# A change to a kernel

A Trainium2 kernel in raw Bass. Each change is traced through the code before it is run; then its result is given, and at the end why.

## The inputs

From the reference program:

~~~python
kernel_name = 'mk_audio_tower_d2_tok_audfeat1024_r4_413e8f'
~~~

The reference program's inputs, by name, type and shape:

~~~text
x: float32 [8, 128, 256]
L0_tok_W: float32 [256, 128]
L0_tok_b: float32 [256]
L0_attn_Wq: float32 [256, 256]
L0_attn_Wk: float32 [256, 256]
L0_attn_Wv: float32 [256, 256]
L0_attn_Wo: float32 [256, 256]
L0_attn_bo: float32 [256]
L0_ffn_gate_w: float32 [8, 256]
L0_ffn_gate_b: float32 [8]
L0_ffn_w1: float32 [8, 256, 1024]
L0_ffn_b1: float32 [8, 1024]
L0_ffn_w2: float32 [8, 1024, 256]
L0_ffn_b2: float32 [8, 256]
L1_attn_ln_gamma: float32 [256]
L1_attn_ln_beta: float32 [256]
L1_attn_Wq: float32 [256, 256]
L1_attn_bq: float32 [256]
L1_attn_Wk: float32 [256, 256]
L1_attn_bk: float32 [256]
L1_attn_Wv: float32 [256, 256]
L1_attn_bv: float32 [256]
L1_attn_Wo: float32 [256, 256]
L1_attn_bo: float32 [256]
L1_attn_mu: float32 [1, 1, 1, 1]
L1_ffn_weight: float32 [256, 256]
L1_ffn_bias: float32 [256]
~~~

## The kernel

This version passes the check below. Parts that the changes do not touch are left out, as marked.

~~~python
from contextlib import ExitStack
import concourse.bass as bass
from concourse import mybir
F32 = mybir.dt.float32
BF16 = mybir.dt.bfloat16
I32 = mybir.dt.int32
U32 = mybir.dt.uint32
U8 = mybir.dt.uint8
U16 = mybir.dt.uint16
ALU = mybir.AluOpType
ACT = mybir.ActivationFunctionType
AX = mybir.AxisListType.X
P = 128
B, C_IN, T = 8, 128, 256
D, HEADS = 256, 16
# ... lines 16 to 18 left out
TOKENS = TILES * P
# ... lines 20 to 22 left out
TOPK = 2
PAIRS = HEADS // 2
MOE_TILES = (TOKENS * TOPK + EXPERTS * (P - 1)) // P
SLOTS = MOE_TILES * P
# ... lines 27 to 37 left out
EARLY = 6
W1_BUFS = 3
EARLY_TILES, EARLY_BATCHES = 8, 5
PREPARED = 112 * 1024
# ... lines 42 to 47 stand in the diff
def wait(eng, sem, count):
    if not (isinstance(count, int) and count <= 0):
        eng.wait_ge(sem, count)
def stages(batch, first, last):
# ... lines 52 to 59 left out
def tower_kernel(nc, a, out):
    with ExitStack() as ctx:
        def sb(name, shape, dt):
            return ctx.enter_context(nc.sbuf_tensor(name, shape, dt))
# ... lines 64 to 66 left out
        ident = sb("ident", [P, P], F32)
# ... lines 68 to 75 left out
        tok_b = sb("tok_b", [P, D], F32)
        bo0 = sb("bo0", [P, D], F32)
        bv1 = sb("bv1", [P, D], F32)
        bo1 = sb("bo1", [P, D], F32)
# ... lines 80 to 85 stand in the diff
        iota8 = sb("iota8", [P, EXPERTS], F32)
        w8s = sb("w8s", [P, 4], F32)
        iota_t = sb("iota_t", [P, MOE_TILES], F32)
        cand = sb("cand", [P, 1], I32)
# ... lines 90 to 100 left out
        passed = sb("passed", [P, MOE_TILES], BF16)
# ... lines 102 to 119 left out
        tile_e = sb("tile_e", [1, MOE_TILES], I32)
        tile_row = sb("tile_row", [1, MOE_TILES], I32)
        tile_c = sb("tile_c", [1, MOE_TILES], I32)
        tile_ef = sb("tile_ef", [1, MOE_TILES], F32)
        tile_16 = sb("tile_16", [1, MOE_TILES], F32)
# ... lines 125 to 189 left out
        stackq1, stackk1 = [carve([HEADS, T], BF16, 2)], [carve([HEADS, T], BF16, 2)]
# ... lines 191 to 233 left out
        psum = ctx.enter_context(nc.psum_tensor("psum", [P, 8, 512], F32))
# ... lines 235 to 247 left out
        names = """w_tok w_heads w_in settle consts ones_done wT_mm wT_done
# ... lines 249 to 253 left out
            w_exp p_step plan_mm p_const place_step zfill bias_done
            tx_mm xtT_done l1_lo l1_hi reluA reluD l2_mm y_ev
            comb_done n_mv n_eps n_rstd n_stat n_xh n_xT_mm n_xT_done n_q_mm n_k_mm n_v_mm
            n_qh n_kh n_qr n_kr n_qm n_km n_ql n_kl n_v_done n_stkq n_stkk set_done
            s1_mm f1_done s2_mm f2_done prodD n_pv n_oa n_ot1 n_rr n_on n_ot2 n_oT n_wo n_hbo n_h3
# ... lines 259 to 263 left out
        y_st = [sem(f"y_st{u}") for u in range(2)]
        o_out = [sem(f"o_out{u}") for u in range(2)]
        y_in = [sem(f"y_in{u}") for u in range(2)]
        S = {n: sem(n) for n in names}
# ... lines 268 to 299 left out
            for e in experts:
                n = eng.value_load(cnt[0:1, e:e + 1], min_val=0, max_val=TOKENS)
                eng.dma_start(xg[bass.ds(n + e * CAP, P), :], zeros[:]).then_inc(S["zfill"], 16)
        EARLY_VALID, EARLY_GRID, EARLY_READ, EARLY_E, EARLY_STEPS = 1, 5, 8, 9, 11
# ... lines 304 to 309 stand in the diff
        ROUNDER = 1.5 * 2.0 ** 20
        W8_STEPS = 11
        SCALE_STEP = 6
        BACK_STEP = SCALE_STEP + 2
# ... lines 314 to 321 left out
        def quantised(dve, link, x, scale, y, e, t):
            link(dve.tensor_scalar(y, x, scale, FP8_MAX, ALU.mult, ALU.min))
            link(dve.tensor_single_scalar(e, y.bitcast(I32), EXPONENT, op=ALU.bitwise_and))
            link(dve.tensor_scalar(e.bitcast(F32), e.bitcast(F32), 2.0 ** -6, ROUNDER, ALU.max, ALU.mult))
            link(dve.scalar_tensor_tensor(out=t, in0=y, scalar=-FP8_MAX, in1=e.bitcast(F32), op0=ALU.max, op1=ALU.add))
        def moe_tiles(iteration):
            for i in range(-3, MOE_TILES):
                iteration(i, i % 2)
        def has(i):
            return 0 <= i < MOE_TILES
# ... lines 332 to 344 left out
        HALF = HC // 2
        with nc.Block() as block:
            @block.sync
            def _(sp):
# ... lines 349 to 361 left out
                for i, name in enumerate(["L1_attn_Wq", "L1_attn_Wk", "L1_attn_Wv", "L1_attn_Wo"]):
                    sp.dma_start(wraw[:, 4 + i], a[name].rearrange("(j p) i -> p j i", p=P)).then_inc(S["w_in"], 16)
                sp.dma_start(graw[0:EXPERTS, :], a["L0_ffn_gate_w"]).then_inc(S["w_in"], 16)
                sp.dma_start(b1raw[0:EXPERTS, :], a["L0_ffn_b1"]).then_inc(S["w_in"], 16)
                for dst, name in ((bv1, "L1_attn_bv"), (bo1, "L1_attn_bo")):
                    spread_row(dst, name, S["w_in"])
                sp.wait_ge(S["consts"], 15)
                sp.wait_ge(S["set_done"], 1)
                sp.dma_start(xg[TOKENS:TOKENS + P, :], zeros[:]).then_inc(S["zfill"], 16)
                sp.dma_start(stackk[SHIFT_ROW:SHIFT_ROW + 1].rearrange("o u h t -> o (u h t)").rearrange("o (a b) -> o a b", b=P),
                             onesb[0:2 * HEADS * QT, :]).then_inc(S["w_in"], 16)
                with nc.allow_non_contiguous_dma(reason="256 scalars each, one per partition"):
                    sp.dma_start(ffn_b[:], a["L1_ffn_bias"].rearrange("(j p) -> p j", p=P)).then_inc(S["w_in"], 16)
                    for i, name in enumerate(["L1_attn_ln_gamma", "L1_attn_ln_beta", "L1_attn_bq", "L1_attn_bk"]):
                        if i < 2:
                            sp.dma_start(cols[:, i, :], a[name].rearrange("(j p) -> p j", p=P)).then_inc(S["w_in"], 16)
                            continue
                        for j in range(DC):
                            sp.dma_start(cols[:, i, j:j + 1], a[name][j * P:(j + 1) * P].rearrange("(h d o) -> d h o", h=HALVES, o=1)
                                         ).then_inc(S["w_in"], 16)
# ... lines 382 to 386 left out
                def spread(b, u, part, which, done, landed):
                    sp.wait_ge(done, b + 1)
# ... lines 389 to 391 left out
                    stack = (stackq, stackk)[which]
# ... lines 393 to 395 left out
                def iteration(b, u, k):
# ... lines 397 to 402 left out
                    if isinstance(b, int) and b == 1:
                        sp.wait_ge(S["wT_mm"], WT_STEPS)
# ... lines 405 to 429 left out
                def spread(b, u, part, which, done, landed):
                    sp.wait_ge(done, b + 1)
                    if part == 0 and which == 0:
                        settled(sp)
                        wait(sp, S["s2_mm"], PAIRS * (b - 1))
                    stack = (stackq1, stackk1)[which]
                    for slot in (Q_SLOTS, K_SLOTS)[which][part]:
                        sp.dma_start(stack[u][DH * slot:DH * (slot + 1)].rearrange("d h t -> d (h t)"),
                                     n_qkp[which][:, part].rearrange("p j t -> p (j t)")).then_inc(landed, 16)
                def tile(i, u):
                    if i == 2:
                        sp.dma_start(w8, a["L1_ffn_weight"].rearrange("(j p) i -> p j i", p=P)).then_inc(S["w8_in"], 16)
                    if i + 3 == EARLY_TILES:
# ... lines 443 to 446 left out
                    if has(i + 3) and i + 3 >= 1:
                        wait(sp, S["tx_mm"], i + 2)
                        load_tile(sp, i + 3)
                        wait(sp, S["l1_hi"], i + 4 - W1_BUFS)
# ... lines 451 to 453 left out
                    if has(i):
                        sp.wait_ge(S["y_ev"], i + 1)
                        sp.dma_start(yg[i * P:(i + 1) * P, :], yt[:, u]).then_inc(y_st[u], 16)
# ... lines 457 to 460 left out
                    if i == 35:
                        spread(0, 0, 1, 0, S["n_qm"], S["n_stkq"])
                        spread(0, 0, 1, 1, S["n_km"], S["n_stkk"])
                    if i == 36:
# ... lines 465 to 471 stand in the diff
                        spread(b + 1, 1 - u, 1, 0, S["n_qm"], S["n_stkq"])
                        spread(b + 1, 1 - u, 1, 1, S["n_km"], S["n_stkk"])
                        spread(b + 1, 1 - u, 2, 0, S["n_ql"], S["n_stkq"])
                        spread(b + 1, 1 - u, 2, 1, S["n_kl"], S["n_stkk"])
# ... lines 476 to 482 left out
            def _(pool):
                pool.memset(ident[:], 0.0).then_inc(S["consts"], 1)
                pool.wait_ge(S["consts"], 1)
                pool.affine_select(out=ident[:], in_=ident[:], compare_op=ALU.not_equal, fill=1.0, base=0,
                                   pattern=[[-1, P]], channel_multiplier=1).then_inc(S["consts"], 1)
                pool.memset(half_exp[:], -0.5).then_inc(S["consts"], 1)
                pool.memset(identb[:], 0.0).then_inc(S["consts"], 1)
                pool.memset(causal[:], 0.0).then_inc(S["consts"], 1)
                pool.memset(before[:], 0.0).then_inc(S["consts"], 1)
                pool.memset(onesb[:], 1.0).then_inc(S["consts"], 1)
                pool.memset(ones_row[:], 1.0).then_inc(S["consts"], 1)
                pool.memset(run[:], 0.0).then_inc(S["consts"], 1)
                pool.iota(iota8[:], pattern=[[1, EXPERTS]], base=0, channel_multiplier=0,
                          allow_small_or_imprecise_dtypes=True).then_inc(S["consts"], 1)
                pool.iota(iota_t[:], pattern=[[1, MOE_TILES]], base=0, channel_multiplier=0,
                          allow_small_or_imprecise_dtypes=True).then_inc(S["consts"], 1)
                pool.iota(cand[:], pattern=[[1, 1]], base=0, channel_multiplier=1).then_inc(S["consts"], 1)
                pool.wait_ge(S["consts"], 12)
                pool.affine_select(out=before[:], in_=before[:], compare_op=ALU.is_ge, fill=1.0, base=0,
                                   pattern=[[-1, P]], channel_multiplier=1).then_inc(S["consts"], 1)
                pool.affine_select(out=identb[:], in_=identb[:], compare_op=ALU.not_equal, fill=1.0, base=0,
                                   pattern=[[-1, P]], channel_multiplier=1).then_inc(S["consts"], 1)
                pool.affine_select(out=causal[:], in_=causal[:], compare_op=ALU.is_ge, fill=NEG, base=0,
                                   pattern=[[-1, P]], channel_multiplier=1).then_inc(S["consts"], 1)
                pool.memset(zeros[:], 0.0).then_inc(S["set_done"], 1)
                pool.dma_start(gate_b[:], row(a["L0_ffn_gate_b"]).to_broadcast([P, EXPERTS])).then_inc(scat[0], 16)
                pool.dma_start(neg_mu[:], a["L1_attn_mu"].rearrange("a b c d -> (a b) (c d)").to_broadcast([P, 1])
                               ).then_inc(scat[1], 16)
                def norm_scale(b, n, got, s_eps, s_rstd):
                    pool.wait_ge(got, QT * (b + 1))
                    settled(pool)
                    pool.tensor_scalar(veps[:, n, :], mv[:, n, :, 1], LN_EPS, None, ALU.add).then_inc(s_eps, 1)
                    pool.wait_ge(s_eps, b + 1)
                    pool.tensor_tensor(rstd[:, n, :], veps[:, n, :], half_exp[:], ALU.pow).then_inc(s_rstd, 1)
                def iteration(b, u, k):
                    if stages(b - 1, 0, LAST):
                        if isinstance(b, int) and b == 1:
                            pool.wait_ge(S["w_in"], LATE_LOADS)
                        pool.wait_ge(S["xh_done"], QT * b)
                        v = h[:, bass.ds((b - 1) * QT, QT), :]
                        pool.tensor_tensor(v, v, bo0[:].rearrange("p (o d) -> p o d", o=1).to_broadcast([P, QT, D]),
                                           ALU.add).then_inc(S["hbo_done"], 1)
# ... lines 525 to 537 left out
                def scale1(b, n, got, s_eps, s_rstd):
# ... lines 539 to 541 left out
                    pool.tensor_scalar(n_veps[:, n, :], n_mom[:, n, :, 1], scale, shift, ALU.mult, ALU.add).then_inc(s_eps, 1)
                    pool.wait_ge(s_eps, b + 1)
                    pool.tensor_tensor(n_rs[:, n, :], n_veps[:, n, :], half_exp[:], ALU.pow).then_inc(s_rstd, 1)
                def gather(b):
                    done = min(EARLY_TILES + 2 * EXPERTS, MOE_TILES) if b == 0 else min(2 * EXPERTS * (b + 1), MOE_TILES)
                    pool.wait_ge(S["place_step"], PLACE_STEPS)
                    for u in range(2):
                        pool.wait_ge(y_st[u], 16 * ((done + 1 - u) // 2))
                    wait(pool, S["comb_done"], 4 * b)
                    for c in range(TOPK):
                        for q in range(QT):
                            pool.indirect_dma_start(
                                out=n_y[:, c, q, :], out_offset=None, in_=yg[0:done * P, :],
                                in_offset=bass.IndirectOffsetOnAxis(ap=pos[:, c, b * QT + q:b * QT + q + 1], axis=0)
                            ).then_inc(y_in[b % 2], 16)
                def iteration(b, u, k):
                    if stages(b - 1, 0, LAST):
                        pool.wait_ge(S["n_xh"], QT * b)
                        v = h[:, bass.ds((b - 1) * QT, QT), :]
                        pool.tensor_tensor(v, v, bo1[:].rearrange("p (o d) -> p o d", o=1).to_broadcast([P, QT, D]),
                                           ALU.add).then_inc(S["n_hbo"], 1)
                    if stages(b + 3, 4, LAST):
                        gather(b + 3)
                    if stages(b + 2, 0, LAST):
                        scale1(b + 2, 0, S["n_mv"], S["n_eps"], S["n_rstd"])
                    if b == 0:
# ... lines 568 to 573 stand in the diff
                gather(2)
                all_batches(iteration)
            @block.scalar
            def _(act):
                def weight_copy(n):
# ... lines 579 to 584 left out
                    act.activation(w, src, ACT.Copy, scale=DH ** -0.5 if n % 4 == 0 else 1.0).then_inc(S["wT_done"], 1)
                def late_copies():
                    for n in range(4, 8):
                        weight_copy(n)
                    act.wait_ge(S["wT_mm"], WT_STEPS)
                    act.copy(gate_wT[:].rearrange("p c e -> p (c e)"), psum[:, 5, 0:DC * EXPERTS]).then_inc(S["wT_done"], 1)
                    act.copy(b1T[:].rearrange("p c e -> p (c e)"), psum[:, 5, P:P + HC * EXPERTS]).then_inc(S["wT_done"], 1)
                    act.wait_ge(S["w_in"], LATE_LOADS)
                    act.mul(cols[:, 2, :], cols[:, 2, :], DH ** -0.5).then_inc(S["wT_done"], 1)
                    act.wait_ge(scat[1], 16)
                    act.mul(neg_mu[:], neg_mu[:], -1.0).then_inc(S["wT_done"], 1)
                act.wait_ge(S["wT_mm"], 1)
                act.activation(tok_wT[:], misc[0][:, 0:D], ACT.Copy, scale=0.5).then_inc(S["wT_done"], 1)
# ... lines 598 to 657 left out
                    act.wait_ge(S["ot2_mm"], B)
                    act.wait_ge(S["wo_mm"], LAST)
                    act.copy(oT.rearrange("p c t -> p (c t)"), turned[:, 1, :]).then_inc(S["oT_done"], 1)
                FIRST = (ACT.Exp, ACT.Sigmoid)
# ... lines 662 to 668 stand in the diff
                    for j in range(DC):
                        ins = act.activation(n_qkp[which][:, 0, j], projected(b, which)[:, j * T:(j + 1) * T], ACT.Identity,
                                             bias=cols[:, 2 + which, j:j + 1])
                    ins.then_inc(done, 1)
                def second_part(b, which, got, done):
                    act.wait_ge(got, b + 1)
                    act.copy(n_qkp[which][:, 1], n_qkr[which]).then_inc(done, 1)
                def turned_x(b, c):
                    act.wait_ge(S["n_xT_mm"], b + 1)
                    wait(act, S["n_v_mm"], b)
                    act.activation(n_xT[:, c], side(b)[:, c * T:(c + 1) * T], ACT.Identity,
                                   scale=cols[:, 0, c:c + 1], bias=cols[:, 1, c:c + 1]).then_inc(S["n_xT_done"], 1)
                def tile(i, u):
                    v = 1 - u
                    if has(i + 1):
                        act.wait_ge(S["bias_done"], i + 2)
                        act.wait_ge(S["l1_lo"], i + 2)
                        wait(act, S["l2_mm"], i)
                        for c in range(HALF):
                            ins = act.activation(hidT[:, v, c, :], psum[:, 2 * v, c * P:(c + 1) * P], ACT.Relu,
                                                 bias=b1c[:, v, c:c + 1])
                        ins.then_inc(S["reluA"], 1)
# ... lines 691 to 694 left out
                    if has(i + 2):
                        act.wait_ge(S["tx_mm"], i + 3)
                        wait(act, S["l1_hi"], i + 1)
# ... lines 698 to 718 left out
                def iteration(b, u, k):
                    v = 1 - u
                    def pass1(p):
                        if stages(b, 0, LAST):
                            act.wait_ge(S["s1_mm"], PAIRS * b + p + 1)
                            if b == 0 and p == 0:
                                act.wait_ge(S["y_ev"], MOE_TILES)
# ... lines 726 to 754 left out
                    if stages(b, 0, LAST):
                        for p in range(PAIRS):
                            act.wait_ge(S["s2_mm"], PAIRS * b + p + 1)
# ... lines 758 to 771 left out
                def rounded(b):
# ... lines 773 to 775 left out
                    for j in range(DC):
                        ins = act.activation(f_o[:, b % 2, j], psum[:, 4 + b % 2, j * T:(j + 1) * T], ACT.Identity,
                                             scale=scale_o, bias=ffn_b[:, j:j + 1])
                    ins.then_inc(S["f_o"], 1)
# ... lines 780 to 790 left out
            def _(dve):
# ... lines 792 to 795 left out
                def candidates():
                    dve.wait_ge(S["consts"], 15)
                    dve.tensor_single_scalar(cand_e[:], cand[:], EXPERTS - 1, op=ALU.bitwise_and).then_inc(S["p_const"], 1)
                    dve.wait_ge(S["p_const"], 1)
                    dve.tensor_copy(cand_f[:, 0:1], cand[:]).then_inc(S["p_const"], 1)
                    dve.tensor_copy(cand_f[:, 1:2], cand_e[:]).then_inc(S["p_const"], 1)
                    dve.wait_ge(S["p_const"], 3)
                    dve.tensor_tensor(cand_min[:], cand_f[:, 0:1], cand_f[:, 1:2], ALU.subtract).then_inc(S["p_const"], 1)
                    dve.wait_ge(S["p_const"], 4)
                    dve.tensor_scalar(cand_min[:], cand_min[:], float(P // EXPERTS), None, ALU.mult).then_inc(S["p_const"], 1)
                    dve.wait_ge(S["p_const"], 5)
                    dve.tensor_tensor(cand_sel[:], iota8[:], cand_f[:, 1:2].to_broadcast([P, EXPERTS]), ALU.is_equal
                                      ).then_inc(S["p_const"], 1)
                    dve.tensor_scalar(cand_full[:], cand_min[:], float(P - 1), None, ALU.add).then_inc(S["p_const"], 1)
                    dve.wait_ge(S["p_const"], 7)
                def split_rest(b, which, first, rest):
                    dve.wait_ge(first, b + 1)
                    dve.tensor_tensor(qkr[which], misc[which].rearrange("p (c t) -> p c t", c=DC), qkp[which][:, 0],
                                      ALU.subtract).then_inc(rest, 1)
                def split_last(b, which, second, last):
                    dve.wait_ge(second, b + 1)
                    dve.tensor_tensor(qkp[which][:, 2], qkr[which], qkp[which][:, 1], ALU.subtract).then_inc(last, 1)
# ... lines 818 to 825 left out
                def normalise(b, n, dst, s_rstd, s_out):
                    dve.wait_ge(s_rstd, b + 1)
                    for q in range(QT):
                        dve.tensor_scalar(dst(q), h[:, one(b * QT + q), :], mv[:, n, q, 0:1], rstd[:, n, q:q + 1],
                                          ALU.subtract, ALU.mult).then_inc(s_out, 1)
                GATE_STEPS = 13
                step = [0]
                def link(g, ins):
                    step[0] += 1
                    ins.then_inc(S["g_step"], 1)
                    dve.wait_ge(S["g_step"], g * GATE_STEPS + step[0])
                def gate_logits(g, bank=misc[1]):
# ... lines 838 to 842 left out
                    ins = dve.tensor_tensor(g_l[:], bank[:, 0:QT * EXPERTS].rearrange("p (q e) -> p q e", q=QT),
# ... lines 844 to 846 left out
                    dve.tensor_tensor(g_l[:], g_l[:], over(g_m[:, 0, :], 2, QE), ALU.subtract).then_inc(S["gl_done"], 1)
                def choose_experts(g):
# ... lines 849 to 854 left out
                    for q in range(QT):
                        ins = dve.max(top[:, q, :], g_p[:, q, :])
                    link(g, ins)
                    settled(dve)
                    for q in range(QT):
                        ins = dve.max_index(topi[:, q, :], top[:, q, :], g_p[:, q, :])
# ... lines 861 to 931 left out
                def iteration(b, u, k):
# ... lines 933 to 980 left out
                    if stages(b + 2, 0, LAST):
# ... lines 982 to 984 left out
                        dve.tensor_scalar(xs, x, ALPHA, None, ALU.mult).then_inc(S["xs_done"], 1)
                        dve.wait_ge(S["xs_done"], b + 3)
                        wait(dve, S["ew_done"], b + 2)
                        dve.tensor_tensor_scan(fw, decay, xs, x[:, 0:1], ALU.mult, ALU.add).then_inc(S["scans_done"], 1)
                        dve.tensor_tensor_scan(bw[:, ::-1], decay, xs[:, ::-1], x[:, T - 1:T], ALU.mult,
                                               ALU.add).then_inc(S["scans_done"], 1)
                        dve.wait_ge(S["scans_done"], 2 * (b + 3))
                        wait(dve, S["tok_mm"], b + 2)
                        dve.tensor_tensor(ew, fw, bw, ALU.add).then_inc(S["ew_done"], 1)
                    if stages(b + 1, 0, LAST):
                        split_last(b + 1, 1, S["km_done"], S["kl_done"])
                    if stages(b - 1, 0, LAST):
# ... lines 997 to 999 left out
                        dve.tensor_tensor(v, misc[1].rearrange("p (q d) -> p q d", q=QT), v, ALU.add).then_inc(S["h1_done"], 1)
# ... lines 1001 to 1005 left out
                    if stages(b + 2, 0, LAST):
                        dve.wait_ge(S["tok_mm"], b + 3)
                        v = h[:, bass.ds((b + 2) * QT, QT), :]
                        dve.tensor_tensor(v, misc[0].rearrange("p (q d) -> p q d", q=QT),
                                          tok_b[:].rearrange("p (o d) -> p o d", o=1).to_broadcast([P, QT, D]),
                                          ALU.add).then_inc(S["h0_done"], 1)
# ... lines 1012 to 1029 left out
                def drain_turned():
# ... lines 1031 to 1034 left out
                    for q in range(QT):
                        dve.wait_ge(S["rr_done"], QT * LAST + q + 1)
                        wait(dve, S["ot2_mm"], LAST)
                        dve.tensor_tensor(onat[:, q].rearrange("p (j h d) -> p h j d", j=DC, d=DH),
                                          o1[:, q, :, 0:DH].rearrange("p (h j) d -> p h j d", j=DC),
                                          rr[:, q, :].rearrange("p (h j o) -> p h j o", j=DC, o=1).to_broadcast([P, HALVES, DC, DH]),
                                          ALU.mult).then_inc(S["on_done"], 1)
                def drain_sum():
# ... lines 1043 to 1045 left out
                    dve.tensor_tensor(v, turned[:, 1, :].rearrange("p (q d) -> p q d", q=QT), v, ALU.add).then_inc(S["h1_done"], 1)
# ... lines 1047 to 1059 left out
                def split_rest(b, which, got, rest):
                    dve.wait_ge(got, b + 1)
                    for j in range(DC):
                        ins = dve.scalar_tensor_tensor(out=n_qkr[which][:, j], in0=projected(b, which)[:, j * T:(j + 1) * T],
                                                       scalar=cols[:, 2 + which, j:j + 1], in1=n_qkp[which][:, 0, j],
                                                       op0=ALU.add, op1=ALU.subtract)
                    ins.then_inc(rest, 1)
                def split_last(b, which, second_part, last):
                    dve.wait_ge(second_part, b + 1)
                    dve.tensor_tensor(n_qkp[which][:, 2], n_qkr[which], n_qkp[which][:, 1], ALU.subtract).then_inc(last, 1)
                def multiply(b, u, p):
                    dve.wait_ge(S["f2_done"], PAIRS * b + p + 1)
                    dve.tensor_tensor(first[:, u, p], first[:, u, p], second[:, p % 4], ALU.mult).then_inc(S["prodD"], 1)
                def combine(b):
                    dve.wait_ge(y_in[b % 2], 64 * (b // 2 + 1))
                    for c in range(TOPK):
                        for q in range(QT):
# ... lines 1077 to 1079 left out
                            dve.scalar_tensor_tensor(out=h[:, n, :], in0=n_y[:, c, q, :], scalar=gates[:, n, c:c + 1],
                                                     in1=h[:, n, :], op0=ALU.mult, op1=ALU.add).then_inc(S["comb_done"], 1)
                    dve.wait_ge(S["comb_done"], 4 * (b + 1))
                def norm1(b):
                    wait(dve, S["n_xT_mm"], b)
                    dve.wait_ge(S["n_rstd"], b + 1)
                    for q in range(QT):
                        dve.tensor_scalar(n_xh[:, q:q + 1, :], h[:, one(b * QT + q), :], n_mom[:, 0, q, 0:1],
                                          n_rs[:, 0, q:q + 1], ALU.subtract, ALU.mult).then_inc(S["n_xh"], 1)
# ... lines 1089 to 1091 left out
                def biased_v(b, u):
                    dve.wait_ge(S["n_v_mm"], b + 1)
                    dve.tensor_tensor(n_vaug[:, u, :, :, 0:DH], side(b).rearrange("p (q h d) -> p q h d", q=QT, h=HEADS),
                                      bv1[:].rearrange("p (o h d) -> p o h d", o=1, h=HEADS).to_broadcast([P, QT, HEADS, DH]),
                                      ALU.add).then_inc(S["n_v_done"], 1)
# ... lines 1097 to 1099 left out
                def chain(ins):
                    steps[0] += 1
                    ins.then_inc(S["w8_step"], 1)
                    dve.wait_ge(S["w8_step"], steps[0])
                placed = [0]
                def settle_place(ins):
                    placed[0] += 1
                    ins.then_inc(S["place_step"], 1)
# ... lines 1108 to 1118 left out
                def slots_before(of, total):
                    settle_place(dve.tensor_tensor(slot_t, slot_b, over(of, 1, SE), ALU.min))
                    settle_place(dve.tensor_reduce(total, slot_t, AX, ALU.add))
                def slot_levels():
                    settle_place(dve.tensor_tensor(slot_b, over(iota8[:], 1, SE), over(slot_f[:, 1], 2, SE), ALU.is_le))
                    settle_place(dve.tensor_tensor(slot_b, slot_b, over(slot_f[:, 0], 2, SE), ALU.add))
                    slots_before(chosen_of[:], slot_s[:, 0])
                def slot_counts():
                    settle_place(dve.tensor_tensor(slot_b, over(iota8[:], 1, SE), over(slot_f[:, 1], 2, SE), ALU.is_lt))
                    settle_place(dve.tensor_tensor(slot_b, slot_b, over(slot_f[:, 0], 2, SE), ALU.add))
                    slots_before(chosen_of[:], slot_s[:, 1])
                    slots_before(tiles_of[:], slot_s[:, 2])
                def tile_slots():
                    kept, total, flag = slot_s[:, 1], slot_s[:, 2], slot_s[:, 0]
                    settle_place(dve.tensor_tensor(flag, flag, kept, ALU.subtract))
                    settle_place(dve.tensor_tensor(total, total, kept, ALU.subtract))
                    settle_place(dve.tensor_scalar(total, total, float(EARLY_TILES), None, ALU.add))
                    settle_place(dve.tensor_tensor(kept, kept, total, ALU.subtract))
                    settle_place(dve.tensor_tensor(kept, kept, flag, ALU.mult))
                    settle_place(dve.tensor_tensor(total, total, kept, ALU.add))
                    settle_place(dve.scalar_tensor_tensor(out=slots, in0=total, scalar=float(P), in1=slot_f[:, 2],
                                                          op0=ALU.mult, op1=ALU.add))
                    assert placed[0] == PLACE_STEPS, placed[0]
# ... lines 1142 to 1145 left out
                def weight_scale():
# ... lines 1147 to 1149 left out
                    chain(dve.reciprocal(w8s[:, 0:1], w8s[:, 1:2]))
                    chain(dve.tensor_scalar(w8s[:, 2:3], w8s[:, 0:1], FP8_MAX, FP8_MAX, ALU.mult, ALU.min))
                    chain(dve.reciprocal(w8s[:, 3:4], w8s[:, 2:3]))
                def weight_rounded():
# ... lines 1154 to 1159 stand in the diff
                        e = expert_of(i + 1)
                        wait(dve, S["reluA"], i)
                        dve.tensor_copy(b1c[:, v, :], b1T[:, :, one(e)].rearrange("p c o -> p (c o)")).then_inc(S["bias_done"], 1)
                        dve.wait_ge(S["bias_done"], i + 2)
                        dve.wait_ge(S["l1_hi"], i + 2)
                        wait(dve, S["l2_mm"], i)
                        for c in range(HALF, HC):
                            ins = dve.tensor_scalar(hidT[:, v, c, :], psum[:, 2 * v + 1, (c - HALF) * P:(c - HALF + 1) * P],
                                                    b1c[:, v, c:c + 1], 0.0, ALU.add, ALU.max)
                        ins.then_inc(S["reluD"], 1)
# ... lines 1170 to 1180 left out
                    if has(i):
                        e = expert_of(i)
                        dve.wait_ge(S["l2_mm"], i + 1)
                        wait(dve, y_st[u], 16 * (i // 2))
                        dve.tensor_tensor(yt[:, u], y_bank, b2r[:, one(e), :].rearrange("p o d -> p (o d)"),
                                          ALU.add).then_inc(S["y_ev"], 1)
# ... lines 1187 to 1193 left out
                        late_valid()
                    if i == 4:
                        late_list()
                    if i == 11:
# ... lines 1198 to 1203 stand in the diff
                        slot_counts()
                    if i == 14:
                        tile_slots()
                    if i == 26:
# ... lines 1208 to 1234 left out
                def iteration(b, u, k):
# ... lines 1236 to 1238 left out
                    if stages(b - 1, 0, LAST):
# ... lines 1240 to 1244 left out
                        for q in range(QT):
                            dve.wait_ge(S["n_rr"], QT * (b - 1) + q + 1)
                            wait(dve, S["n_ot2"], b - 1)
                            dve.tensor_tensor(n_onat[:, q].rearrange("p (j h d) -> p h j d", j=DC, d=DH),
                                              o1[:, q, :, 0:DH].rearrange("p (h j) d -> p h j d", j=DC),
                                              n_rr[:, q, :].rearrange("p (h j o) -> p h j o", j=DC, o=1).to_broadcast([P, HALVES, DC, DH]),
                                              ALU.mult).then_inc(S["n_on"], 1)
# ... lines 1252 to 1263 left out
                    if stages(b - 1, 0, LAST):
# ... lines 1265 to 1267 left out
                        dve.tensor_tensor(hv, misc[0].rearrange("p (q d) -> p q d", q=QT), hv, ALU.add).then_inc(S["n_h3"], 1)
# ... lines 1269 to 1283 left out
                    if stages(b - 1, 0, LAST):
                        dve.wait_ge(S["m_rstd"], b)
                        for q in range(QT):
                            dve.tensor_scalar(x3[:, one((b - 1) * QT + q), :], h[:, one((b - 1) * QT + q), :],
                                              n_mom[:, 1, q, 0:1], n_rs[:, 1, q:q + 1], ALU.subtract,
                                              ALU.mult).then_inc(S["x3_done"], 1)
# ... lines 1290 to 1298 left out
                def settle_scale(ins):
                    q_steps[0] += 1
                    ins.then_inc(S["q_step"], 1)
# ... lines 1302 to 1314 left out
                def quantise(b):
# ... lines 1316 to 1325 left out
                    dve.tensor_tensor(f_q[:, u].rearrange("p q d -> p (q d)"), f_e, f_t, ALU.subtract).then_inc(S["qz_q"], 1)
# ... lines 1327 to 1342 left out
            def _(pe):
                pe.wait_ge(S["w_tok"], 2 * 16)
                pe.wait_ge(S["consts"], 2)
# ... lines 1346 to 1354 left out
                def late_turns():
                    pe.wait_ge(S["w_in"], LATE_LOADS)
                    pe.wait_ge(S["wT_done"], 5)
# ... lines 1358 to 1366 left out
                def turn(bank, src, done):
# ... lines 1368 to 1370 left out
                    mm.then_inc(done, 1)
                def project_rows(bank, w, done):
# ... lines 1373 to 1376 left out
                    mm.then_inc(done, 1)
# ... lines 1378 to 1383 left out
                def scores_for_max(b, u, p):
# ... lines 1385 to 1391 left out
                    for i in range(2):
                        hd = 2 * p + i
# ... lines 1394 to 1401 left out
                def shifted_scores(b, u, p):
# ... lines 1403 to 1406 left out
                    for i in range(2):
                        hd = 2 * p + i
# ... lines 1409 to 1430 left out
                def iteration(b, u, k):
# ... lines 1432 to 1449 left out
                    if isinstance(b, int) and b == 0:
                        late_turns()
                        turned_input()
                        pe.wait_ge(S["wT_done"], WT_STEPS + 3)
                        pe.wait_ge(S["consts"], 15)
# ... lines 1455 to 1481 left out
                    if stages(b + 1, 0, LAST):
                        pe.wait_ge(S["xT_done"], b + 2)
                        if isinstance(b, int) and b == -1:
                            pe.wait_ge(S["wT_done"], 5)
# ... lines 1486 to 1517 left out
                    if stages(b + 2, 0, LAST):
                        pe.wait_ge(S["ew_done"], b + 3)
                        upto(pe, "qr_done", b + 1)
                        if isinstance(b, int) and b == -2:
                            pe.wait_ge(S["wT_done"], 1)
# ... lines 1523 to 1573 left out
                def drain_turned():
                    pe.wait_ge(S["oa_done"], B)
                    for q in range(QT):
                        for g in range(4):
                            mm = pe.transpose(turned[:, q, g * P:(g + 1) * P], oa[:, g, q * P:(q + 1) * P], ident[:])
# ... lines 1579 to 1590 left out
                def late_cands():
                    pe.wait_ge(S["p_step"], GRID_STEP)
                    pe.matmul(plan_cand, onesb[:], passed[:, 0:MOE_TILES - EARLY_TILES], start=True, stop=True
                              ).then_inc(S["plan_mm"], 1)
                def turn(bank, src, done):
                    for c in range(DC):
                        for q in range(QT):
                            mm = pe.transpose(bank[:, c * T + q * P:c * T + (q + 1) * P], src(q, c), ident[:])
                    mm.then_inc(done, 1)
                def project_rows(bank, w, done):
# ... lines 1601 to 1603 left out
                                           start=(c == 0), stop=(c == DC - 1))
                    mm.then_inc(done, 1)
                def project_token_tile(bank, x, w, q):
                    for c in range(DC):
# ... lines 1608 to 1619 stand in the diff
                    products_made(pe, b, 2 * g)
                    products_made(pe, b, 2 * g + 1)
                    if g == 0:
                        pe.wait_ge(S["n_v_done"], b + 1)
                        wait(pe, S["n_on"], QT * b)
                    for kt in range(QT):
                        for i in range(4):
                            mm = pe.matmul(pv_out[32 * i:32 * i + 32, g], n_vaug[:, u, kt, head_of(4 * g + i), :],
                                           first[:, u, 2 * g + i // 2, i % 2, kt * T:(kt + 1) * T],
                                           start=(kt == 0), stop=(kt == QT - 1))
# ... lines 1630 to 1640 left out
                def first_layer(i, v):
# ... lines 1642 to 1652 left out
                    mm.then_inc(S["l1_hi"], 1)
                def tile(i, u):
# ... lines 1655 to 1670 left out
                    if has(i + 2):
                        pe.wait_ge(x_ld[u], 16 * ((i + 2) // 2 + 1))
                        wait(pe, S["xtT_done"], i + 2)
                        for c in range(DC):
                            mm = pe.transpose(x_bank[:, c * P:(c + 1) * P], xt_in[:, u, c * P:(c + 1) * P], ident[:])
                        mm.then_inc(S["tx_mm"], 1)
                    if has(i):
                        if i == W8_TILE + 1:
                            pe.wait_ge(S["w8_step"], 1)
                            pe.transpose(w8_am, w8s[:, 0:1].to_broadcast([P, P]), ident[:]).then_inc(S["w8_mm"], 1)
# ... lines 1681 to 1690 left out
                        if i == EARLY_TILES:
# ... lines 1692 to 1695 left out
                        wait(pe, S["y_ev"], i)
# ... lines 1697 to 1699 left out
                        mm.then_inc(S["l2_mm"], 1)
# ... lines 1701 to 1721 left out
                moe_tiles(tile)
                def iteration(b, u, k):
                    v = 1 - u
                    def pass1(p):
# ... lines 1726 to 1731 stand in the diff
                            if p < 2:
# ... lines 1733 to 1739 stand in the diff
                    if stages(b - 1, 0, LAST):
                        weigh_values(b - 1, v, 2)
                    pass1(1)
                    pass1(2)
# ... lines 1744 to 1750 left out
                    if stages(b - 1, 0, LAST):
                        pe.wait_ge(S["n_oa"], b)
                        for q in range(QT):
                            for g in range(4):
                                mm = pe.transpose(turned[:, q, g * P:(g + 1) * P], n_oa[:, g, q * P:(q + 1) * P], ident[:])
# ... lines 1756 to 1773 left out
                    if stages(b, 0, LAST):
                        for p in range(PAIRS):
                            if p < 2:
# ... lines 1777 to 1783 stand in the diff
                            if p == 6:
                                weigh_values(b, u, 0)
                        weigh_values(b, u, 1)
                all_batches(iteration)
                pe.wait_ge(S["q_step"], 1)
                pe.transpose(psum[:, 0, 0:P], amax_x.to_broadcast([P, P]), ident[:]).then_inc(S["am_mm"], 1)
# ... lines 1790 to 1844 left out
~~~

## The check

Each version is built for the chip and then run in the instruction-level simulator with its race detector on. The run must end, and the outputs must be finite and agree with the reference within bounds. A version can fail by a data race, a semaphore race, a deadlock, NaN or inf, wrong values, a read of memory that it has not written, or a refusal by the build. The simulator fills memory that was never written with NaN and refuses most reads of bytes that still belong to an earlier tile.

## Change 1, to the kernel above

~~~diff
--- before.py
+++ after.py
@@ -42,6 +42,8 @@
 SLOTS6 = 6
 ROWS = SLOTS6 * DH
 SHIFT_ROW = ROWS
+MU_PARTS = 3
+MU_ROWS = ROWS + MU_PARTS
 Q_SLOTS = ((0, 1, 2), (3, 4), (5,))
 K_SLOTS = ((0, 3, 5), (1, 4), (2,))
 HALVES = HEADS // 2
@@ -80,6 +82,8 @@
         ffn_b = sb("ffn_b", [P, DC], F32)
         cols = sb("cols", [P, 4, DC], F32)
         neg_mu = sb("neg_mu", [P, 1], F32)
+        mu_p = sb("mu_p", [P, 2], BF16)
+        mu_r = sb("mu_r", [P, 3], F32)
         ones_row = sb("ones_row", [1, P], F32)
         onesb = sb("onesb", [P, P], BF16)
         before = sb("before", [P, P], BF16)
@@ -304,6 +308,9 @@
         COUNT_STEP, VALID_STEP, GRID_STEP, TILE_E_STEP = 12, 14, 17, 20
         LATE_LOADS = 17 * 16
         WT_STEPS = 10
+        CONST_STEPS = 7
+        MU_STEPS = CONST_STEPS + 7
+        ROW_CONSTS = 15
         PLAN_STEPS = 22
         PLACE_STEPS = 22
         EXPONENT = 0x7F800000
@@ -465,7 +472,17 @@
                         spread(0, 0, 2, 0, S["n_ql"], S["n_stkq"])
                         spread(0, 0, 2, 1, S["n_kl"], S["n_stkk"])
                 moe_tiles(tile)
+                def mu_rows_copied():
+                    sp.wait_ge(S["l2_mm"], MOE_TILES)
+                    sp.wait_ge(S["y_ev"], MOE_TILES)
+                    for u in range(2):
+                        sp.wait_ge(y_st[u], 16 * ((MOE_TILES + 1 - u) // 2))
+                    sp.wait_ge(S["consts"], ROW_CONSTS + 2)
+                    for stack in (stackq1, stackk1):
+                        sp.dma_start(stack[1][ROWS:MU_ROWS], stack[0][ROWS:MU_ROWS]).then_inc(S["w_in"], 16)
                 def iteration(b, u, k):
+                    if b == 0:
+                        mu_rows_copied()
                     if stages(b + 1, 0, LAST):
                         spread(b + 1, 1 - u, 0, 0, S["n_qh"], S["n_stkq"])
                         spread(b + 1, 1 - u, 0, 1, S["n_kh"], S["n_stkk"])
@@ -568,6 +585,13 @@
                         gather(3)
                     if stages(b - 1, 0, LAST):
                         scale1(b - 1, 1, S["m_mv"], S["m_eps"], S["m_rstd"])
+                pool.wait_ge(S["l1_hi"], EARLY_TILES + 2)
+                pool.memset(stackq1[0][ROWS:P], 1.0).then_inc(S["consts"], 1)
+                pool.wait_ge(S["consts"], ROW_CONSTS + 1)
+                pool.wait_ge(S["p_const"], MU_STEPS)
+                pool.tensor_scalar(stackk1[0][ROWS:P], stackq1[0][ROWS:P], mu_r[ROWS:P, 2:3], None, ALU.mult
+                                   ).then_inc(S["consts"], 1)
+                pool.wait_ge(S["consts"], ROW_CONSTS + 2)
                 for b in range(2):
                     gather(b)
                     scale1(b, 0, S["n_mv"], S["n_eps"], S["n_rstd"])
@@ -662,7 +686,7 @@
                 def function(out, in_, f):
                     if f == ACT.Exp:
                         return act.activation(out, in_, ACT.Exp)
-                    return act.activation(out, in_, ACT.Sigmoid, bias=neg_mu[:])
+                    return act.activation(out, in_, ACT.Sigmoid)
                 def high(b, which, got, landed, done):
                     act.wait_ge(got, b + 1)
                     wait(act, landed, 16 * SLOTS6 * b)
@@ -1154,6 +1178,23 @@
                     quantised(dve, chain, w8, w8s[:, 2:3], w8, w8e.bitcast(I32), w8)
                     chain(dve.tensor_tensor(w8q, w8, w8e, ALU.subtract))
                     assert steps[0] == W8_STEPS
+                mu_steps = [CONST_STEPS]
+                def mu_link(ins):
+                    mu_steps[0] += 1
+                    ins.then_inc(S["p_const"], 1)
+                    dve.wait_ge(S["p_const"], mu_steps[0])
+                def mu_parts():
+                    dve.wait_ge(S["wT_done"], WT_STEPS + 3)
+                    mu_link(dve.tensor_copy(mu_p[:, 0:1], neg_mu[:]))
+                    mu_link(dve.tensor_tensor(mu_r[:, 0:1], neg_mu[:], mu_p[:, 0:1], ALU.subtract))
+                    mu_link(dve.tensor_copy(mu_p[:, 1:2], mu_r[:, 0:1]))
+                    mu_link(dve.tensor_tensor(mu_r[:, 1:2], mu_r[:, 0:1], mu_p[:, 1:2], ALU.subtract))
+                    mu_link(dve.tensor_tensor(mu_r[:, 2:3], mu_p[:, 0:1], ident[:, ROWS:ROWS + 1], ALU.mult))
+                    mu_link(dve.scalar_tensor_tensor(out=mu_r[:, 2:3], in0=mu_p[:, 1:2], scalar=ident[:, ROWS + 1:ROWS + 2],
+                                                     in1=mu_r[:, 2:3], op0=ALU.mult, op1=ALU.add))
+                    mu_link(dve.scalar_tensor_tensor(out=mu_r[:, 2:3], in0=mu_r[:, 1:2], scalar=ident[:, ROWS + 2:ROWS + 3],
+                                                     in1=mu_r[:, 2:3], op0=ALU.mult, op1=ALU.add))
+                    assert mu_steps[0] == MU_STEPS
                 def tile(i, u):
                     v = 1 - u
                     if has(i + 1):
@@ -1198,6 +1239,8 @@
                         dve.memset(n_vaug[:, :, :, :, DH:32], 1.0).then_inc(S["set_done"], 1)
                         dve.memset(amax[:, 1], 0.0).then_inc(S["set_done"], 1)
                         split_slots()
+                    if i == 7:
+                        mu_parts()
                     if i == 12:
                         slot_levels()
                     if i == 13:
@@ -1608,12 +1651,12 @@
                         mm = pe.matmul(bank[:, q * D:(q + 1) * D], x[:, c, q * P:(q + 1) * P], w1T[:, w, c, :],
                                        start=(c == 0), stop=(c == DC - 1))
                     return mm
-                def scores(b, u, p, done):
+                def scores(b, u, p, done, rows):
                     for i in range(2):
                         hd = 2 * p + i
                         for kt in range(QT):
                             mm = pe.matmul(area[p % 2][:, i, kt * T:(kt + 1) * T],
-                                           stackk1[u][0:ROWS, hd, kt * P:(kt + 1) * P], stackq1[u][0:ROWS, hd, :],
+                                           stackk1[u][0:rows, hd, kt * P:(kt + 1) * P], stackq1[u][0:rows, hd, :],
                                            start=True, stop=True)
                     mm.then_inc(done, 1)
                 def weigh_values(b, u, g):
@@ -1726,6 +1769,9 @@
                         if stages(b, 0, LAST):
                             if b == 0 and p == 0:
                                 pe.wait_ge(S["set_done"], 3)
+                                pe.wait_ge(S["consts"], ROW_CONSTS + 2)
+                            if b == 1 and p == 0:
+                                pe.wait_ge(S["w_in"], LATE_LOADS + 2 * 16)
                             if p == 0:
                                 pe.wait_ge(S["n_stkq"], 16 * SLOTS6 * (b + 1))
                                 pe.wait_ge(S["n_stkk"], 16 * SLOTS6 * (b + 1))
@@ -1733,7 +1779,7 @@
                                 wait(pe, S["f2_done"], PAIRS * b - 1 + p)
                             else:
                                 pe.wait_ge(S["f1_done"], PAIRS * b + p - 1)
-                            scores(b, u, p, S["s1_mm"])
+                            scores(b, u, p, S["s1_mm"], (ROWS, MU_ROWS)[u])
                     if stages(b + 1, 0, LAST):
                         turned_input(b + 1)
                     pass1(0)
@@ -1777,7 +1823,7 @@
                                 pe.wait_ge(S["f1_done"], PAIRS * b + 7 + p)
                             else:
                                 pe.wait_ge(S["f2_done"], PAIRS * b + p - 1)
-                            scores(b, u, p, S["s2_mm"])
+                            scores(b, u, p, S["s2_mm"], (ROWS, MU_ROWS)[v])
                             if 1 <= p <= 5:
                                 idle_product()
                                 idle_product()
~~~

### Trace

1. The diff, hunk by hunk.
- Constants: `MU_PARTS = 3`, `MU_ROWS = ROWS + 3`.
- New SBUF tensors `mu_p` [128, 2] bf16 and `mu_r` [128, 3] fp32.
- Constants: `CONST_STEPS = 7`, `MU_STEPS = 14`, `ROW_CONSTS = 15`.
- SP: `mu_rows_copied` at b == 0; two DMAs `stack[0][ROWS:MU_ROWS]` to `stack[1][ROWS:MU_ROWS]`, +16 each on `w_in`; waits on `l2_mm`, `y_ev`, `y_st`, `consts` 17.
- Pool: wait `l1_hi` >= 10, memset of `stackq1[0][ROWS:P]`, tensor_scalar into `stackk1[0][ROWS:P]`; two more `consts` increments.
- ACT: the Sigmoid loses `bias=neg_mu[:]`.
- DVE: `mu_parts`, seven steps on `p_const`; reads `neg_mu` and `ident`.
- DVE: `mu_parts()` is called at MoE tile 7.
- PE: `scores` takes `rows`.
- PE: waits `consts` >= 17 (b == 0) and `w_in` >= 304 (b == 1).
- PE: pass 1 contracts `(ROWS, MU_ROWS)[u]` rows, pass 2 `(ROWS, MU_ROWS)[v]`.

2. Numbers. D = 256 and HEADS = 16 give DH = 16, so ROWS = 96 and MU_ROWS = 99. T = 256 gives QT = 2, and 8 batches give 16 token tiles, TOKENS = 2048. EXPERTS = 8 follows the name `iota8`, so MOE_TILES = (4096 + 1016) // 128 = 39. SBUF grows by 16 bytes of data.

3. The `consts` count. The Pool preamble increments it 2 (ident) + 7 (memsets) + 3 (iotas) = 12, which matches `wait_ge(S["consts"], 12)`, and three affine_selects bring it to 15. The new memset gives 16 and the multiply 17. Can the older waits on 15 be met by the new increments? The Pool reaches the memset only after `l1_hi` >= 10, and PE has passed `pe.wait_ge(S["consts"], 15)` before any MoE tile. The waits on 16 and 17 each have one possible producer.

4. The `p_const` count. `candidates()` increments 1, 2, 1, 1, 2 = 7 and ends on `wait_ge(S["p_const"], 7)`. `mu_parts` links 8 to 14, each followed by its own wait, so every same-engine read-after-write is covered. All increments come from DVE, and Pool's wait on 14 is the last of them.

5. Is `neg_mu` negated before `mu_parts` reads it? `wT_done` increments: tok_wT 1, eight weight copies, gate_wT and b1T make 11, `act.mul(cols[:, 2, :]...)` is the 12th, `act.mul(neg_mu...)` the 13th. The first four weight copies fall in left-out lines; PE's wait on 5 agrees with them. `WT_STEPS + 3` = 13 names the negation, so the read is ordered.

6. Values. `mu_r[:, 2]` = hi·ident[:, 96] + mid·ident[:, 97] + lo·ident[:, 98]: partition 96 holds hi, 97 mid, 98 lo, the rest zero. The k rows 96..98 get 1.0 times these parts in bf16 and the q rows get 1.0, so the contraction adds hi + mid + lo, close to -mu at fp32 precision. `ident` is complete at `consts` 2. Operands: all DVE inputs start at partition 0. The Pool operands start at partition 96 with 32 partitions, all in SBUF. The matmul contracts 99 <= 128 partitions from partition 0.

7. Which pass gets the rows? `FIRST = (ACT.Exp, ACT.Sigmoid)` pairs u = 0 with Exp first and u = 1 with Sigmoid first; the indexing lines are left out. b = 0: pass 1 uses 96 rows, pass 2 uses 99 rows of buffer 0. b = 1: pass 1 uses 99 rows of buffer 1, pass 2 uses 96. b = 7, u = 1, repeats b = 1. The Sigmoid pass carries -mu each time.

8. How many buffers does `stackq1` have? The printed line is `stackq1, stackk1 = [carve([HEADS, T], BF16, 2)], [carve([HEADS, T], BF16, 2)]`, one entry each, yet `scores` indexes `[u]` with u = 1. The second entries come from left-out lines. Buffer 1 is therefore carved separately, and the new waits on `l2_mm`, `y_ev` and `y_st` treat it as lying over MoE buffers. With 39 tiles the `y_st` waits are 320 and 304, the full counts of 20 and 19 stores. PE readers up to the last second-layer matmul, the DVE evacuation and the stores are ordered before the copy.

9. Copy against its readers. The DMAs follow `consts` >= 17, which follows the memset and the multiply. PE reads rows 96..98 of buffer 1 first at b = 1, after `w_in` >= 272 + 32 = 304. Printed `w_in` loads: 4 + 2 + 2 + 1 + 1 + 2 + 4 = 16, with one more in left-out lines for LATE_LOADS = 17·16. 304 is the full sum, so no partial count meets it. The older waits on 272 sit in layer 0, and SP issues the copies only after `l2_mm` = 39, which lies downstream of them. The `spread` writes touch rows 0..95 only, so the mu rows survive later batches.

10. The Pool memset over buffer 0. It writes partitions 96..127 of `stackq1[0]`, 8 KiB per partition, guarded only by `l1_hi` >= EARLY_TILES + 2 = 10; the multiply then writes the same partitions of `stackk1[0]`. What held those bytes earlier? The carve map is left out. SP's own writes to buffer 0 come late in the MoE loop (tiles 35, 36 printed), while this write can come near tile 9. `l1_hi` >= 10 orders PE's first layers of tiles 0..9 and everything those waited for: layer 0 attention on PE, and weight loads for the early tiles. The multiply also follows DVE at tile 7. The constant `PREPARED` and the EARLY_TILES offset suggest a region for weights of tiles 0..7, whose second-layer matmul for tile 7 precedes first layer 9 in PE order if `first_layer(i + 1)` runs per tile. Matmuls complete in program order, as the Trainium skill page "PSUM — Partial Sum Buffer" states. This fits the wait, but the occupant cannot be confirmed from printed lines.

11. Deadlock? Pool now holds `gather(0)` behind `l1_hi` 10 and `p_const` 14. PE first layer 9 needs token and weight loads from SP and ACT work, none printed as needing a Pool instruction after this point. `gather(0)` itself waits for stores of 24 tiles, a later event. Beyond that tile's own waits, `mu_parts` at DVE tile 7 needs only `wT_done` 13. SP at b = 0 now delays `spread(1, ...)` until the MoE ends; PE's MoE tiles finish before its layer 1 loop, which is where `n_stkq` for batch 1 is awaited. `y_st` totals come from stores SP has already issued. No cycle shows.

12. Weighing. Counts on `consts`, `p_const`, `wT_done`, `w_in` and `y_st` agree, every new read has a writer, and the arithmetic reproduces the bias. The riskiest new access is the Pool write to `stackq1[0][ROWS:P]` and `stackk1[0][ROWS:P]` over carved bytes, closed as far as printed by `pool.wait_ge(S["l1_hi"], EARLY_TILES + 2)`. A data race there is possible but not shown. The forecast is a pass.

Verdict before the run: it passes the check (chance of passing: 66 in 100).

### Result

The version passed the check. It also gave the right result on a Trainium2 chip.

## Why change 1 passed

A near version failed with a data race:

~~~text
RaceCondition: Serialization hazard (Pool instruction with Q7 core 0 reading SBUF partitions 96-111 then Pool instruction with Q7 core 6 reading SBUF partitions 96-111): the earlier instruction is Pool instruction #97 and engine Pool is only synchronized with Pool instructions through #96 when the current instruction issues; two Q7 cores both reading, or both writing, the same 16 SBUF partitions at the same time can corrupt data and hang the Pool engine (seen on trn2 hardware). Make the Pool engine wait for the earlier instruction's completion before it issues the current one.
Earlier instruction:
[cut]
~~~

From that version to this one:

~~~diff
--- before.py
+++ after.py
@@ -592,4 +592,5 @@
                 pool.tensor_scalar(stackk1[0][ROWS:P], stackq1[0][ROWS:P], mu_r[ROWS:P, 2:3], None, ALU.mult
                                    ).then_inc(S["consts"], 1)
+                pool.wait_ge(S["consts"], ROW_CONSTS + 2)
                 for b in range(2):
                     gather(b)
~~~

The weak point was the Pool multiply `pool.tensor_scalar(stackk1[0][ROWS:P], stackq1[0][ROWS:P], mu_r[ROWS:P, 2:3], ...)`, which covers partitions 96..127, and the Pool work after it. The line that keeps it right is the `pool.wait_ge(S["consts"], ROW_CONSTS + 2)` that follows: 17 is the multiply's own increment.

The rule comes from the message: two Q7 cores must not both read, or both write, the same 16 SBUF partitions at once, so Pool must wait for the earlier instruction's completion. Without the wait, Pool's last wait on `consts` is 16, the memset. That fits "through #96", and #97 is the multiply: it is the only Pool work between the wait on 16 and the added wait, which waits on its increment alone and removes the fault. The later instruction is likely the first `indirect_dma_start` of `gather(0)`, the next Pool instruction after the multiply, with core 6 on partitions 96-111. The printed waits in `gather(0)` on `place_step` and `y_st` do not depend on the multiply, and the PE and SP waits on 17 do not hold Pool.

The Trainium skill page "GPSIMD Engine Reference" says consecutive Pool instructions are no barrier between cores, and it warns of stale reads after a write. No chip run of the near version is shown. This version was right on a chip.

The trace in hindsight. Steps 3 to 9 decided the forecast, and their counts hold: `consts` 15 to 17, `p_const` 14, `wT_done` 13, `w_in` 304, `y_st` 320 and 304. The trace missed the hazard that the near version shows. Step 6 noted Pool operands that "start at partition 96" and drew nothing from it, and no step asked what Pool's own wait on 17 guards. Steps 2, 5, 7, 8, 9 and 10 rested on left-out lines or a guess: EXPERTS, four weight copies, the `FIRST` indexing, the carve map, the 17th load. The run settles step 10's doubt: the detector found no race over the carved bytes behind `l1_hi` >= 10.

To carry over. When a change adds a Pool instruction on a partition range that does not start at 0, check that Pool itself waits for that instruction's completion before its next instruction in which a different Q7 core also reads, or also writes, those partitions. Waits by other engines on that count do not by themselves order Pool.
